# A change to a kernel

A Trainium2 kernel in raw Bass. Each change is traced through the code before it is run; then its result is given, and at the end why.

## The inputs

From the reference program:

~~~python
kernel_name = 'mk_rec_standalone_d1_rec_r8_585824'
_drawn_inputs = setup_inputs
def setup_inputs(seed: int=0):
    np.random.seed(seed)
    _w = jnp.asarray
    def _rec_inputs():
        import jax
        import jax.numpy as jnp
        _rk = jax.random.key(seed)
        r_x = -0.000154596 + 0.999967 * jax.random.normal(jax.random.fold_in(_rk, 1), (2048, 64, 128), jnp.float32)
        return r_x
    r_x = _rec_inputs()
    def _L0_rec_setup():
        import jax, jax.numpy as jnp
        import numpy as np
        B, F, E = (2048, 64, 128)
        ATT_D, HEADS = (32, 4)
        def _split_heads(t):
            b, f, _ = t.shape
            return t.reshape(b, f, HEADS, ATT_D).transpose(2, 0, 1, 3)
        key = jax.random.key(seed)
        k0, k1, k2, k3, k4 = jax.random.split(key, 5)
        return {'x': jax.random.normal(k0, (B, F, E), dtype=jnp.float32), 'W_query': jax.random.normal(k1, (E, ATT_D * HEADS), dtype=jnp.float32) * 0.05, 'W_key': jax.random.normal(k2, (E, ATT_D * HEADS), dtype=jnp.float32) * 0.05, 'W_value': jax.random.normal(k3, (E, ATT_D * HEADS), dtype=jnp.float32) * 0.05, 'W_res': jax.random.normal(k4, (E, ATT_D * HEADS), dtype=jnp.float32) * 0.05}
    _L0_rec_all = _L0_rec_setup()
    _L0_rec_in = {k: v for k, v in _L0_rec_all.items() if k in ('W_query', 'W_key', 'W_value', 'W_res')}
    del _L0_rec_all
    return {'r_x': r_x, 'L0_rec_W_query': _L0_rec_in['W_query'], 'L0_rec_W_key': _L0_rec_in['W_key'], 'L0_rec_W_value': _L0_rec_in['W_value'], 'L0_rec_W_res': _L0_rec_in['W_res']}
def setup_inputs(seed=0):
    import zlib
    import numpy as np
    out = dict(_drawn_inputs(seed))
    spreads = {}
    factors = {}
    for name, (base, spread) in spreads.items():
        noise = np.random.default_rng([zlib.crc32(name.encode()), seed]).standard_normal(out[name].shape)
        drawn = base * np.exp(spread * noise) if base else spread * noise
        out[name] = jnp.asarray(drawn.astype(out[name].dtype))
    for name, factor in factors.items():
        out[name] = (out[name] * factor).astype(out[name].dtype)
    return out
~~~

## The kernel

This version passes the check below.

~~~python
from contextlib import ExitStack
import concourse.bass as bass
from concourse import mybir
F32 = mybir.dt.float32
F32R = mybir.dt.float32r
ALU = mybir.AluOpType
ACT = mybir.ActivationFunctionType
AX_X = mybir.AxisListType.X
P = 128
HEADS = 4
D = 32
F = 64
BLK = 32
PAIRS = 2
SEQS = 2
TILES = 4
HALF = 2
BANK = 512
TOK = TILES * P
HTOK = HALF * P
VW = D + 1
O_AT = TILES * F
RING = 4
def attention_program(nc, x, w_query, w_key, w_value, w_res, out):
    B, _, E = x.shape
    COLS = HEADS * D
    assert E == P and COLS == P and x.shape[1] == F and F * SEQS == P
    N = B // (SEQS * TILES)
    assert N * SEQS * TILES == B and N % RING == 0 and N > 2 * RING
    x_blocks = x.rearrange("(n u s) (g t) (b i) -> n b t (u s g) i", u=TILES, s=SEQS, t=BLK, i=BLK)
    out_bodies = out.rearrange("(n u s) f e -> n (s f) u e", u=TILES, s=SEQS)
    with ExitStack() as ctx:
        def sb(name, shape, dt=F32):
            return ctx.enter_context(nc.sbuf_tensor(name, shape, dt))
        def banks(name, n=1):
            return ctx.enter_context(nc.psum_tensor(name, [P, n * BANK], F32))
        def sem(name):
            return ctx.enter_context(nc.semaphore(name))
        ident = sb("ident", [P, P])
        w_raw = sb("w_raw", [P, 4, COLS])
        w_hi = sb("w_hi", [P, 4, COLS], F32R)
        w_lo = sb("w_lo", [P, 4, COLS], F32R)
        x_in = sb("x_in", [P, 2, TOK])
        x_t = sb("x_t", [P, TOK])
        x_hi = [sb(f"x_hi{n}", [P, TOK], F32R) for n in range(RING)]
        x_lo = [sb(f"x_lo{n}", [P, TOK], F32R) for n in range(RING)]
        y = sb("y", [P, 2, TILES, COLS])
        qk = sb("qk", [P, 2, 2, HTOK])
        vr = [sb(f"vr{n}", [P, 2, 4, HALF, PAIRS, VW]) for n in range(RING)]
        v_diag = [sb(f"v_diag{n}", [P, SEQS, 2, HALF, PAIRS, 2, VW]) for n in range(2)]
        row_max = sb("row_max", [P, HEADS * TILES])
        shifted = [sb(f"shifted{n}", [P, TILES, HEADS, F]) for n in range(2)]
        probs_t = sb("probs_t", [P, 2, HALF * PAIRS, P])
        inv_sum = sb("inv_sum", [P, TILES, HEADS])
        attn = sb("attn", [P, 2, TILES, HEADS, D])
        ps_so = banks("ps_so", HEADS)
        ps_qk, ps_vr, ps_pt = banks("ps_qk"), banks("ps_vr"), banks("ps_pt")
        w_loaded = sem("w_loaded")
        x_loaded = [sem(f"x_loaded{n}") for n in range(2)]
        y_stored = [sem(f"y_stored{n}") for n in range(2)]
        ident_zero, ident_ready = sem("ident_zero"), sem("ident_ready")
        ones_ready, diag_zero = sem("ones_ready"), sem("diag_zero")
        whi_ready, wlo_ready = sem("whi_ready"), sem("wlo_ready")
        xt_done, xhi_ready, xlo_ready = sem("xt_done"), sem("xhi_ready"), sem("xlo_ready")
        s_done, max_ready, shifted_ready = sem("s_done"), sem("max_ready"), sem("shifted_ready")
        v_moved = sem("v_moved")
        o_done, inv_ready, attn_ready, y_ready = sem("o_done"), sem("inv_ready"), sem("attn_ready"), sem("y_ready")
        qk_done, qk_ready = sem("qk_done"), sem("qk_ready")
        vr_done, vr_ready = sem("vr_done"), sem("vr_ready")
        pt_done, pt_ready, sum_ready = sem("pt_done"), sem("pt_ready"), sem("sum_ready")
        block = ctx.enter_context(nc.Block())
        def run(step):
            for i in range(N + 3):
                step(i, i % RING)
        def run_looped(engine, step):
            for i in range(RING):
                step(i, i)
            with engine.Fori(1, N // RING - 1) as ring:
                for n in range(RING):
                    step(ring * RING + n, n)
            for i in range(N - RING, N + 2):
                step(i, i % RING)
        def has(i):
            return not isinstance(i, int) or 0 <= i < N
        def halves(i, a):
            return i * 2 + a + 1
        def dma_count(i, n, each):
            return (i - n % 2) * (8 * each) + 16 * each
        @block.sync
        def _(sp):
            def load(i, n):
                for b in range(E // BLK):
                    sp.dma_start(x_in[b * BLK:(b + 1) * BLK, n % 2].rearrange("t (c i) -> t c i", i=BLK),
                                 x_blocks[i, b]).then_inc(x_loaded[n % 2], 16)
            def step(i, n):
                if has(i + 4):
                    sp.wait_ge(xt_done, i + 3)
                    load(i + 4, n)
                if has(i - 3):
                    sp.wait_ge(y_ready, i - 2)
                    sp.dma_start(out_bodies[i - 3], y[:, (n + 1) % 2]).then_inc(y_stored[(n + 1) % 2], 16)
            for i in range(4):
                if i >= 2:
                    sp.wait_ge(xt_done, i - 1)
                load(i, i)
            run(step)
            for n in range(2):
                sp.wait_ge(y_stored[n], 8 * N)
        @block.gpsimd
        def _(pool):
            def step(i, n):
                if has(i - 2):
                    pool.wait_ge(attn_ready, i - 1)
                    if has(i - 4):
                        pool.wait_ge(y_stored[n % 2], dma_count(i - 4, n, 1))
                    for a in range(2):
                        nc.gpsimd.tensor_tensor(
                            y[:, n % 2, a * HALF:(a + 1) * HALF].rearrange("k t (p j d) -> k j (t p) d", j=2, d=D),
                            attn[:, n % 2, a * HALF:(a + 1) * HALF].rearrange("k t (p j) d -> k j (t p) d", j=2),
                            vr[(n + 2) % RING][:, a, 2:4, :, :, 0:D].rearrange("k j t p d -> k j (t p) d"),
                            ALU.add).then_inc(sum_ready, 1)
                if has(i):
                    pool.wait_ge(vr_ready, halves(i, 1))
                    if has(i - 2):
                        pool.wait_ge(o_done, i - 1)
                    if has(i - 2):
                        pool.wait_ge(sum_ready, halves(i - 2, 1))
                    for j in range(2):
                        for m, seq in enumerate((1 - j, j)):
                            nc.gpsimd.tensor_copy(
                                v_diag[n % 2][j * F:(j + 1) * F, seq, :, :, :, j].rearrange("k a t p d -> k a (t p) d"),
                                vr[n][seq * F:(seq + 1) * F, :, j].rearrange("k a t p d -> k a (t p) d"),
                            ).then_inc(v_moved, 1)
                            if m == 0 or j == 1:
                                pool.wait_ge(v_moved, i * 4 + j * 2 + m + 1)
            nc.gpsimd.memset(ident[:, :], 0.0).then_inc(ident_zero, 1)
            for n in range(RING):
                last = nc.gpsimd.memset(vr[n][:, :, :, :, :, :], 1.0)
            last.then_inc(ones_ready, 1)
            for n in range(2):
                last = nc.gpsimd.memset(v_diag[n][:, :, :, :, :, :, :], 0.0)
            last.then_inc(diag_zero, 1)
            pool.wait_ge(diag_zero, 1)
            pool.wait_ge(ident_zero, 1)
            nc.gpsimd.affine_select(out=ident[:, :], in_=ident[:, :], compare_op=ALU.not_equal, fill=1.0, base=0,
                                    pattern=[[-1, P]], channel_multiplier=1).then_inc(ident_ready, 1)
            run(step)
        @block.tensor
        def _(pe):
            def project_qk(i, n, a):
                pe.wait_ge(xlo_ready, i + 1)
                if a == 1 or has(i - 1):
                    pe.wait_ge(qk_ready, halves(i, a) - 1)
                tok = slice(a * HTOK, (a + 1) * HTOK)
                for w in range(2):
                    ps = ps_qk[:, w * HTOK:(w + 1) * HTOK]
                    nc.tensor.matmul(ps, w_hi[:, w, :], x_hi[n][:, tok], start=True, stop=False)
                    nc.tensor.matmul(ps, w_lo[:, w, :], x_hi[n][:, tok], start=False, stop=False)
                    last = nc.tensor.matmul(ps, w_hi[:, w, :], x_lo[n][:, tok], start=False, stop=True)
                last.then_inc(qk_done, 1)
            def project_vr(i, n, a):
                if a == 1 or has(i - 1):
                    pe.wait_ge(vr_ready, halves(i, a) - 1)
                w_vr_hi = w_hi[:, 2:4, :].rearrange("p w c -> p (w c)")
                w_vr_lo = w_lo[:, 2:4, :].rearrange("p w c -> p (w c)")
                for t in range(HALF):
                    ps = ps_vr[:, t * 2 * COLS:(t + 1) * 2 * COLS]
                    tok = slice((a * HALF + t) * P, (a * HALF + t + 1) * P)
                    nc.tensor.matmul(ps, x_hi[n][:, tok], w_vr_hi, start=True, stop=False)
                    nc.tensor.matmul(ps, x_hi[n][:, tok], w_vr_lo, start=False, stop=False)
                    last = nc.tensor.matmul(ps, x_lo[n][:, tok], w_vr_hi, start=False, stop=True)
                last.then_inc(vr_done, 1)
            def score(i, a):
                for u in range(a * HALF, (a + 1) * HALF):
                    for s in range(SEQS):
                        for h in range(HEADS):
                            b = u % HALF * SEQS + s
                            rows, at = slice(h * D, (h + 1) * D), h * BANK + u * F
                            last = nc.tensor.matmul(
                                ps_so[s * F:(s + 1) * F, at:at + F], qk[rows, a, 0, b * F:(b + 1) * F],
                                qk[rows, a, 1, b * F:(b + 1) * F], start=True, stop=True)
                return last
            def transpose_shifted(i, n, a):
                if a == 1 or has(i - 1):
                    pe.wait_ge(pt_ready, halves(i, a) - 1)
                for t in range(HALF):
                    for p in range(PAIRS):
                        c = t * PAIRS + p
                        pair = shifted[n % 2][:, a * HALF + t, p * 2:p * 2 + 2, :].rearrange("q j f -> q (j f)")
                        last = nc.tensor.transpose(ps_pt[:, c * P:(c + 1) * P], pair, ident[:, :])
                last.then_inc(pt_done, 1)
            def weigh_values(i, n):
                for a in range(2):
                    for t in range(HALF):
                        for p in range(PAIRS):
                            for s in range(SEQS):
                                at = (a * HALF + t) * BANK + O_AT + p * 2 * VW
                                last = nc.tensor.matmul(
                                    ps_so[s * F:(s + 1) * F, at:at + 2 * VW],
                                    probs_t[:, a, t * PAIRS + p, s * F:(s + 1) * F],
                                    v_diag[n % 2][:, s, a, t, p].rearrange("k j d -> k (j d)"), start=True, stop=True)
                last.then_inc(o_done, 1)
            def step(i, n):
                if has(i):
                    if has(i - 1):
                        pe.wait_ge(shifted_ready, i)
                    if has(i - 3):
                        pe.wait_ge(attn_ready, i - 2)
                    pe.wait_ge(qk_ready, halves(i, 0))
                    score(i, 0)
                if has(i - 2):
                    pe.wait_ge(pt_ready, halves(i - 2, 1))
                    pe.wait_ge(v_moved, (i - 2) * 4 + 4)
                    if not has(i):
                        pe.wait_ge(shifted_ready, N)
                        pe.wait_ge(attn_ready, i - 2)
                    weigh_values(i - 2, n)
                if has(i):
                    pe.wait_ge(qk_ready, halves(i, 1))
                    score(i, 1).then_inc(s_done, 1)
                if has(i - 1):
                    pe.wait_ge(shifted_ready, i)
                    transpose_shifted(i - 1, n + 1, 0)
                if has(i + 1):
                    project_qk(i + 1, (n + 1) % RING, 0)
                if has(i):
                    project_vr(i, n, 0)
                if has(i - 1):
                    transpose_shifted(i - 1, n + 1, 1)
                if has(i + 1):
                    project_qk(i + 1, (n + 1) % RING, 1)
                if has(i):
                    project_vr(i, n, 1)
            pe.wait_ge(ident_ready, 1)
            pe.wait_ge(wlo_ready, 1)
            project_qk(0, 0, 0)
            project_qk(0, 0, 1)
            run_looped(pe, step)
        @block.scalar
        def _(act):
            def copy_qk(i, a):
                act.wait_ge(qk_done, halves(i, a))
                if has(i - 1):
                    act.wait_ge(s_done, i)
                nc.scalar.copy(qk[:, a].rearrange("p w t -> p (w t)"), ps_qk[:, :]).then_inc(qk_ready, 1)
            def copy_vr(i, n, a):
                act.wait_ge(vr_done, halves(i, a))
                if has(i - 4):
                    act.wait_ge(v_moved, (i - 4) * 4 + 4)
                    act.wait_ge(sum_ready, halves(i - 4, a))
                nc.scalar.copy(
                    vr[n][:, a, :, :, :, 0:D],
                    ps_vr[:, :].rearrange("k (t j p d) -> k j t p d", t=HALF, j=4, p=PAIRS)).then_inc(vr_ready, 1)
            def clip(i, n):
                act.wait_ge(sum_ready, halves(i, 1))
                nc.scalar.activation(y[:, n].rearrange("k t c -> k (t c)"), y[:, n].rearrange("k t c -> k (t c)"),
                                     ACT.Relu).then_inc(y_ready, 1)
            def exp_pt(i, a):
                act.wait_ge(pt_done, halves(i, a))
                if has(i - 1):
                    act.wait_ge(o_done, i)
                nc.scalar.activation(probs_t[:, a].rearrange("p c q -> p (c q)"), ps_pt[:, :],
                                     ACT.Exp).then_inc(pt_ready, 1)
            def step(i, n):
                if has(i - 3):
                    clip(i - 3, (n + 1) % 2)
                if has(i - 1):
                    exp_pt(i - 1, 0)
                if has(i + 1):
                    copy_qk(i + 1, 0)
                if has(i):
                    copy_vr(i, n, 0)
                if has(i - 1):
                    exp_pt(i - 1, 1)
                if has(i + 1):
                    copy_qk(i + 1, 1)
                if has(i):
                    copy_vr(i, n, 1)
            for w, weight in enumerate((w_query, w_key)):
                act.dma_start(w_raw[:, w, :], weight).then_inc(w_loaded, 16)
            for w, weight in ((2, w_value), (3, w_res)):
                for j in range(2):
                    act.dma_start(w_raw[:, w, j * F:(j + 1) * F].rearrange("e (p d) -> e p d", p=PAIRS),
                                  weight.rearrange("e (p j d) -> e j p d", p=PAIRS, j=2)[:, j]).then_inc(w_loaded, 16)
            act.wait_ge(w_loaded, 96)
            nc.scalar.copy(w_hi[:, :, :], w_raw[:, :, :]).then_inc(whi_ready, 1)
            act.wait_ge(ones_ready, 1)
            copy_qk(0, 0)
            copy_qk(0, 1)
            run(step)
        @block.vector
        def _(dve):
            def split_x(i, n):
                dve.wait_ge(x_loaded[n % 2], dma_count(i, n, 4))
                if has(i - 1):
                    dve.wait_ge(xlo_ready, i)
                nc.vector.transpose(x_t[:, :], x_in[:, n % 2]).then_inc(xt_done, 1)
                dve.wait_ge(xt_done, i + 1)
                if has(i - 4):
                    dve.wait_ge(vr_done, halves(i - 4, 1))
                nc.vector.tensor_copy(x_hi[n][:, :], x_t[:, :]).then_inc(xhi_ready, 1)
                dve.wait_ge(xhi_ready, i + 1)
                nc.vector.tensor_tensor(x_lo[n][:, :], x_t[:, :], x_hi[n][:, :].bitcast(F32),
                                        ALU.subtract).then_inc(xlo_ready, 1)
            def step(i, n):
                bank = ps_so[:, :].rearrange("q (h c) -> q h c", h=HEADS)
                scores = bank[:, :, 0:O_AT].rearrange("q h (u f) -> q h u f", f=F)
                heads = bank[:, :, O_AT:O_AT + HEADS * VW].rearrange("q u (h d) -> q u h d", d=VW)
                if has(i):
                    dve.wait_ge(s_done, i + 1)
                    nc.vector.reduce_max(row_max[:, :].rearrange("q (h u) -> q h u", h=HEADS), scores,
                                         AX_X).then_inc(max_ready, 1)
                    dve.wait_ge(max_ready, i + 1)
                    if has(i - 2):
                        dve.wait_ge(pt_done, halves(i - 2, 1))
                    nc.vector.tensor_tensor(shifted[n % 2][:, :].rearrange("q u h f -> q h u f"), scores,
                                            row_max[:, :].rearrange("q (h u) -> q h u", h=HEADS).unsqueeze(3)
                                            .to_broadcast([P, HEADS, TILES, F]),
                                            ALU.subtract).then_inc(shifted_ready, 1)
                if has(i - 2):
                    dve.wait_ge(o_done, i - 1)
                    nc.vector.reciprocal(inv_sum[:, :, :], heads[:, :, :, D]).then_inc(inv_ready, 1)
                    dve.wait_ge(inv_ready, i - 1)
                    if has(i - 4):
                        dve.wait_ge(sum_ready, halves(i - 4, 1))
                    nc.vector.tensor_tensor(
                        attn[:, n % 2], heads[:, :, :, 0:D],
                        inv_sum[:, :, :].unsqueeze(3).to_broadcast([P, TILES, HEADS, D]),
                        ALU.mult).then_inc(attn_ready, 1)
                if has(i + 2):
                    split_x(i + 2, (n + 2) % RING)
            dve.wait_ge(whi_ready, 1)
            nc.vector.tensor_tensor(w_lo[:, :, :], w_raw[:, :, :], w_hi[:, :, :].bitcast(F32),
                                    ALU.subtract).then_inc(wlo_ready, 1)
            split_x(0, 0)
            split_x(1, 1)
            run(step)
_INS = ["r_x", "L0_rec_W_query", "L0_rec_W_key", "L0_rec_W_value", "L0_rec_W_res"]
def kernel(**inputs):
    import numpy as _np
    import concourse.bacc as _bacc
    from concourse import mybir as _mybir
    from concourse.bass_utils import run_bass_kernel_spmd as _run
    nc = _bacc.Bacc("TRN2", target_bir_lowering=False, num_devices=1)
    arrays, args = {}, []
    for name in _INS:
        a = _np.ascontiguousarray(inputs[name])
        arrays[f"in_{name}_dram"] = a
        args.append(nc.dram_tensor(f"in_{name}_dram", a.shape, _mybir.dt.from_np(a.dtype), kind="ExternalInput").ap())
    shape = inputs["r_x"].shape
    out = nc.dram_tensor("out_0_dram", shape, _mybir.dt.float32, kind="ExternalOutput").ap()
    attention_program(nc, *args, out)
    r = _run(nc, [arrays], core_ids=[0])
    return r.results[0]["out_0_dram"]
~~~

## The check

Each version is built for the chip and then run in the instruction-level simulator with its race detector on. The run must end, and the outputs must be finite and agree with the reference within bounds. A version can fail by a data race, a semaphore race, a deadlock, NaN or inf, wrong values, a read of memory that it has not written, or a refusal by the build. The simulator fills memory that was never written with NaN and refuses most reads of bytes that still belong to an earlier tile.

## Change 1, to the kernel above

~~~diff
--- before.py
+++ after.py
@@ -13,13 +13,14 @@
 BLK = 32
 PAIRS = 2
 SEQS = 2
-TILES = 4
+TILES = 8
 HALF = 2
+GROUPS = TILES // HALF
 BANK = 512
 TOK = TILES * P
-HTOK = HALF * P
+GTOK = HALF * P
+QTOK = BANK
 VW = D + 1
-O_AT = TILES * F
 RING = 4
 def attention_program(nc, x, w_query, w_key, w_value, w_res, out):
     B, _, E = x.shape
@@ -45,16 +46,17 @@
         x_hi = [sb(f"x_hi{n}", [P, TOK], F32R) for n in range(RING)]
         x_lo = [sb(f"x_lo{n}", [P, TOK], F32R) for n in range(RING)]
         y = sb("y", [P, 2, TILES, COLS])
-        qk = sb("qk", [P, 2, 2, HTOK])
-        vr = [sb(f"vr{n}", [P, 2, 4, HALF, PAIRS, VW]) for n in range(RING)]
-        v_diag = [sb(f"v_diag{n}", [P, SEQS, 2, HALF, PAIRS, 2, VW]) for n in range(2)]
+        qk = sb("qk", [P, 2, TOK])
+        vr = [sb(f"vr{n}", [P, 4, GROUPS, HALF, PAIRS, VW]) for n in range(RING)]
+        v_diag = [sb(f"v_diag{n}", [P, SEQS, GROUPS, HALF, PAIRS, 2, VW]) for n in range(2)]
         row_max = sb("row_max", [P, HEADS * TILES])
         shifted = [sb(f"shifted{n}", [P, TILES, HEADS, F]) for n in range(2)]
-        probs_t = sb("probs_t", [P, 2, HALF * PAIRS, P])
+        probs_t = sb("probs_t", [P, GROUPS, HALF * PAIRS, P])
         inv_sum = sb("inv_sum", [P, TILES, HEADS])
         attn = sb("attn", [P, 2, TILES, HEADS, D])
         ps_so = banks("ps_so", HEADS)
-        ps_qk, ps_vr, ps_pt = banks("ps_qk"), banks("ps_vr"), banks("ps_pt")
+        ps_qk, ps_vr = banks("ps_qk"), banks("ps_vr")
+        ps_pt = [banks(f"ps_pt{n}") for n in range(2)]
         w_loaded = sem("w_loaded")
         x_loaded = [sem(f"x_loaded{n}") for n in range(2)]
         y_stored = [sem(f"y_stored{n}") for n in range(2)]
@@ -70,7 +72,7 @@
         pt_done, pt_ready, sum_ready = sem("pt_done"), sem("pt_ready"), sem("sum_ready")
         block = ctx.enter_context(nc.Block())
         def run(step):
-            for i in range(N + 3):
+            for i in range(N + 2):
                 step(i, i % RING)
         def run_looped(engine, step):
             for i in range(RING):
@@ -78,10 +80,12 @@
             with engine.Fori(1, N // RING - 1) as ring:
                 for n in range(RING):
                     step(ring * RING + n, n)
-            for i in range(N - RING, N + 2):
+            for i in range(N - RING, N + 1):
                 step(i, i % RING)
         def has(i):
             return not isinstance(i, int) or 0 <= i < N
+        def upto(i, g):
+            return i * GROUPS + g + 1
         def halves(i, a):
             return i * 2 + a + 1
         def dma_count(i, n, each):
@@ -96,9 +100,9 @@
                 if has(i + 4):
                     sp.wait_ge(xt_done, i + 3)
                     load(i + 4, n)
-                if has(i - 3):
-                    sp.wait_ge(y_ready, i - 2)
-                    sp.dma_start(out_bodies[i - 3], y[:, (n + 1) % 2]).then_inc(y_stored[(n + 1) % 2], 16)
+                if has(i - 2):
+                    sp.wait_ge(y_ready, i - 1)
+                    sp.dma_start(out_bodies[i - 2], y[:, n % 2]).then_inc(y_stored[n % 2], 16)
             for i in range(4):
                 if i >= 2:
                     sp.wait_ge(xt_done, i - 1)
@@ -108,31 +112,39 @@
                 sp.wait_ge(y_stored[n], 8 * N)
         @block.gpsimd
         def _(pool):
-            def step(i, n):
-                if has(i - 2):
-                    pool.wait_ge(attn_ready, i - 1)
-                    if has(i - 4):
-                        pool.wait_ge(y_stored[n % 2], dma_count(i - 4, n, 1))
-                    for a in range(2):
-                        nc.gpsimd.tensor_tensor(
-                            y[:, n % 2, a * HALF:(a + 1) * HALF].rearrange("k t (p j d) -> k j (t p) d", j=2, d=D),
-                            attn[:, n % 2, a * HALF:(a + 1) * HALF].rearrange("k t (p j) d -> k j (t p) d", j=2),
-                            vr[(n + 2) % RING][:, a, 2:4, :, :, 0:D].rearrange("k j t p d -> k j (t p) d"),
-                            ALU.add).then_inc(sum_ready, 1)
-                if has(i):
-                    pool.wait_ge(vr_ready, halves(i, 1))
-                    if has(i - 2):
-                        pool.wait_ge(o_done, i - 1)
-                    if has(i - 2):
-                        pool.wait_ge(sum_ready, halves(i - 2, 1))
-                    for j in range(2):
-                        for m, seq in enumerate((1 - j, j)):
-                            nc.gpsimd.tensor_copy(
-                                v_diag[n % 2][j * F:(j + 1) * F, seq, :, :, :, j].rearrange("k a t p d -> k a (t p) d"),
-                                vr[n][seq * F:(seq + 1) * F, :, j].rearrange("k a t p d -> k a (t p) d"),
-                            ).then_inc(v_moved, 1)
-                            if m == 0 or j == 1:
-                                pool.wait_ge(v_moved, i * 4 + j * 2 + m + 1)
+            def add_residual(i, n):
+                pool.wait_ge(attn_ready, i + 1)
+                if has(i - 2):
+                    pool.wait_ge(y_stored[n % 2], dma_count(i - 2, n, 1))
+                for b in range(2):
+                    tiles, groups = slice(b * TILES // 2, (b + 1) * TILES // 2), slice(b * GROUPS // 2, (b + 1) * GROUPS // 2)
+                    nc.gpsimd.tensor_tensor(
+                        y[:, n % 2, tiles].rearrange("k u (p j d) -> k j (u p) d", j=2, d=D),
+                        attn[:, n % 2, tiles].rearrange("k u (p j) d -> k j (u p) d", j=2),
+                        vr[n][:, 2:4, groups, :, :, 0:D].rearrange("k j a t p d -> k j (a t p) d"),
+                        ALU.add).then_inc(sum_ready, 1)
+            def move_values(i, n, b):
+                groups = slice(b * GROUPS // 2, (b + 1) * GROUPS // 2)
+                pool.wait_ge(vr_ready, upto(i, b * 2 + 1))
+                if has(i - 2):
+                    pool.wait_ge(o_done, i - 1)
+                if b == 1 and has(i - 1):
+                    pool.wait_ge(sum_ready, halves(i - 1, 1))
+                for j in range(2):
+                    for m, seq in enumerate((1 - j, j)):
+                        nc.gpsimd.tensor_copy(
+                            v_diag[n % 2][j * F:(j + 1) * F, seq, groups, :, :, j].rearrange("k a t p d -> k (a t p) d"),
+                            vr[n][seq * F:(seq + 1) * F, j, groups].rearrange("k a t p d -> k (a t p) d"),
+                        ).then_inc(v_moved, 1)
+                        if m == 0 or j == 1:
+                            pool.wait_ge(v_moved, i * 8 + b * 4 + j * 2 + m + 1)
+            def step(i, n):
+                if has(i):
+                    move_values(i, n, 0)
+                if has(i - 1):
+                    add_residual(i - 1, (n + 3) % RING)
+                if has(i):
+                    move_values(i, n, 1)
             nc.gpsimd.memset(ident[:, :], 0.0).then_inc(ident_zero, 1)
             for n in range(RING):
                 last = nc.gpsimd.memset(vr[n][:, :, :, :, :, :], 1.0)
@@ -147,20 +159,18 @@
             run(step)
         @block.tensor
         def _(pe):
-            def project_qk(i, n, a):
+            def project_qk(i, n, m, g):
                 pe.wait_ge(xlo_ready, i + 1)
-                if a == 1 or has(i - 1):
-                    pe.wait_ge(qk_ready, halves(i, a) - 1)
-                tok = slice(a * HTOK, (a + 1) * HTOK)
-                for w in range(2):
-                    ps = ps_qk[:, w * HTOK:(w + 1) * HTOK]
-                    nc.tensor.matmul(ps, w_hi[:, w, :], x_hi[n][:, tok], start=True, stop=False)
-                    nc.tensor.matmul(ps, w_lo[:, w, :], x_hi[n][:, tok], start=False, stop=False)
-                    last = nc.tensor.matmul(ps, w_hi[:, w, :], x_lo[n][:, tok], start=False, stop=True)
-                last.then_inc(qk_done, 1)
+                if m + g > 0 or has(i - 1):
+                    pe.wait_ge(qk_ready, upto(i, m * 2 + g) - 1)
+                tok = slice(g * QTOK, (g + 1) * QTOK)
+                nc.tensor.matmul(ps_qk[:, :], w_hi[:, m, :], x_hi[n][:, tok], start=True, stop=False)
+                nc.tensor.matmul(ps_qk[:, :], w_lo[:, m, :], x_hi[n][:, tok], start=False, stop=False)
+                nc.tensor.matmul(ps_qk[:, :], w_hi[:, m, :], x_lo[n][:, tok], start=False,
+                                 stop=True).then_inc(qk_done, 1)
             def project_vr(i, n, a):
-                if a == 1 or has(i - 1):
-                    pe.wait_ge(vr_ready, halves(i, a) - 1)
+                if a > 0 or has(i - 1):
+                    pe.wait_ge(vr_ready, upto(i, a) - 1)
                 w_vr_hi = w_hi[:, 2:4, :].rearrange("p w c -> p (w c)")
                 w_vr_lo = w_lo[:, 2:4, :].rearrange("p w c -> p (w c)")
                 for t in range(HALF):
@@ -170,31 +180,30 @@
                     nc.tensor.matmul(ps, x_hi[n][:, tok], w_vr_lo, start=False, stop=False)
                     last = nc.tensor.matmul(ps, x_lo[n][:, tok], w_vr_hi, start=False, stop=True)
                 last.then_inc(vr_done, 1)
-            def score(i, a):
-                for u in range(a * HALF, (a + 1) * HALF):
+            def score(i):
+                for u in range(TILES):
                     for s in range(SEQS):
                         for h in range(HEADS):
-                            b = u % HALF * SEQS + s
                             rows, at = slice(h * D, (h + 1) * D), h * BANK + u * F
-                            last = nc.tensor.matmul(
-                                ps_so[s * F:(s + 1) * F, at:at + F], qk[rows, a, 0, b * F:(b + 1) * F],
-                                qk[rows, a, 1, b * F:(b + 1) * F], start=True, stop=True)
-                return last
+                            tok = slice((u * SEQS + s) * F, (u * SEQS + s + 1) * F)
+                            last = nc.tensor.matmul(ps_so[s * F:(s + 1) * F, at:at + F], qk[rows, 0, tok],
+                                                    qk[rows, 1, tok], start=True, stop=True)
+                last.then_inc(s_done, 1)
             def transpose_shifted(i, n, a):
-                if a == 1 or has(i - 1):
-                    pe.wait_ge(pt_ready, halves(i, a) - 1)
+                if a >= 2 or has(i - 1):
+                    pe.wait_ge(pt_ready, upto(i, a) - 2)
                 for t in range(HALF):
                     for p in range(PAIRS):
                         c = t * PAIRS + p
                         pair = shifted[n % 2][:, a * HALF + t, p * 2:p * 2 + 2, :].rearrange("q j f -> q (j f)")
-                        last = nc.tensor.transpose(ps_pt[:, c * P:(c + 1) * P], pair, ident[:, :])
+                        last = nc.tensor.transpose(ps_pt[a % 2][:, c * P:(c + 1) * P], pair, ident[:, :])
                 last.then_inc(pt_done, 1)
             def weigh_values(i, n):
-                for a in range(2):
+                for a in range(GROUPS):
                     for t in range(HALF):
                         for p in range(PAIRS):
                             for s in range(SEQS):
-                                at = (a * HALF + t) * BANK + O_AT + p * 2 * VW
+                                at = a * BANK + (t * PAIRS + p) * 2 * VW
                                 last = nc.tensor.matmul(
                                     ps_so[s * F:(s + 1) * F, at:at + 2 * VW],
                                     probs_t[:, a, t * PAIRS + p, s * F:(s + 1) * F],
@@ -202,80 +211,101 @@
                 last.then_inc(o_done, 1)
             def step(i, n):
                 if has(i):
+                    if has(i - 2):
+                        pe.wait_ge(attn_ready, i - 1)
                     if has(i - 1):
                         pe.wait_ge(shifted_ready, i)
-                    if has(i - 3):
-                        pe.wait_ge(attn_ready, i - 2)
-                    pe.wait_ge(qk_ready, halves(i, 0))
-                    score(i, 0)
-                if has(i - 2):
-                    pe.wait_ge(pt_ready, halves(i - 2, 1))
-                    pe.wait_ge(v_moved, (i - 2) * 4 + 4)
-                    if not has(i):
-                        pe.wait_ge(shifted_ready, N)
-                        pe.wait_ge(attn_ready, i - 2)
-                    weigh_values(i - 2, n)
-                if has(i):
-                    pe.wait_ge(qk_ready, halves(i, 1))
-                    score(i, 1).then_inc(s_done, 1)
-                if has(i - 1):
-                    pe.wait_ge(shifted_ready, i)
+                    pe.wait_ge(qk_ready, upto(i, 3))
+                    score(i)
+                else:
+                    pe.wait_ge(shifted_ready, N)
+                    pe.wait_ge(attn_ready, i - 1)
+                if has(i - 1):
                     transpose_shifted(i - 1, n + 1, 0)
                 if has(i + 1):
-                    project_qk(i + 1, (n + 1) % RING, 0)
+                    project_qk(i + 1, (n + 1) % RING, 0, 0)
+                if has(i - 1):
+                    transpose_shifted(i - 1, n + 1, 1)
                 if has(i):
                     project_vr(i, n, 0)
                 if has(i - 1):
-                    transpose_shifted(i - 1, n + 1, 1)
-                if has(i + 1):
-                    project_qk(i + 1, (n + 1) % RING, 1)
+                    transpose_shifted(i - 1, n + 1, 2)
+                if has(i + 1):
+                    project_qk(i + 1, (n + 1) % RING, 0, 1)
+                if has(i - 1):
+                    transpose_shifted(i - 1, n + 1, 3)
                 if has(i):
                     project_vr(i, n, 1)
+                if has(i + 1):
+                    project_qk(i + 1, (n + 1) % RING, 1, 0)
+                if has(i - 1):
+                    pe.wait_ge(v_moved, (i - 1) * 8 + 8)
+                    if has(i):
+                        pe.wait_ge(shifted_ready, i + 1)
+                    pe.wait_ge(pt_ready, upto(i - 1, 3))
+                    weigh_values(i - 1, n + 1)
+                if has(i + 1):
+                    project_qk(i + 1, (n + 1) % RING, 1, 1)
+                if has(i):
+                    project_vr(i, n, 2)
+                    project_vr(i, n, 3)
             pe.wait_ge(ident_ready, 1)
             pe.wait_ge(wlo_ready, 1)
-            project_qk(0, 0, 0)
-            project_qk(0, 0, 1)
+            for m in range(2):
+                for g in range(2):
+                    project_qk(0, 0, m, g)
             run_looped(pe, step)
         @block.scalar
         def _(act):
-            def copy_qk(i, a):
-                act.wait_ge(qk_done, halves(i, a))
+            def copy_qk(i, m, g):
+                act.wait_ge(qk_done, upto(i, m * 2 + g))
                 if has(i - 1):
                     act.wait_ge(s_done, i)
-                nc.scalar.copy(qk[:, a].rearrange("p w t -> p (w t)"), ps_qk[:, :]).then_inc(qk_ready, 1)
+                nc.scalar.copy(qk[:, m, g * QTOK:(g + 1) * QTOK], ps_qk[:, :]).then_inc(qk_ready, 1)
             def copy_vr(i, n, a):
-                act.wait_ge(vr_done, halves(i, a))
+                act.wait_ge(vr_done, upto(i, a))
                 if has(i - 4):
-                    act.wait_ge(v_moved, (i - 4) * 4 + 4)
-                    act.wait_ge(sum_ready, halves(i - 4, a))
+                    act.wait_ge(v_moved, (i - 4) * 8 + 8)
+                    act.wait_ge(sum_ready, halves(i - 4, 1))
                 nc.scalar.copy(
-                    vr[n][:, a, :, :, :, 0:D],
+                    vr[n][:, :, a, :, :, 0:D],
                     ps_vr[:, :].rearrange("k (t j p d) -> k j t p d", t=HALF, j=4, p=PAIRS)).then_inc(vr_ready, 1)
             def clip(i, n):
                 act.wait_ge(sum_ready, halves(i, 1))
-                nc.scalar.activation(y[:, n].rearrange("k t c -> k (t c)"), y[:, n].rearrange("k t c -> k (t c)"),
+                nc.scalar.activation(y[:, n % 2].rearrange("k t c -> k (t c)"), y[:, n % 2].rearrange("k t c -> k (t c)"),
                                      ACT.Relu).then_inc(y_ready, 1)
             def exp_pt(i, a):
-                act.wait_ge(pt_done, halves(i, a))
+                act.wait_ge(pt_done, upto(i, a))
                 if has(i - 1):
                     act.wait_ge(o_done, i)
-                nc.scalar.activation(probs_t[:, a].rearrange("p c q -> p (c q)"), ps_pt[:, :],
+                nc.scalar.activation(probs_t[:, a].rearrange("p c q -> p (c q)"), ps_pt[a % 2][:, :],
                                      ACT.Exp).then_inc(pt_ready, 1)
             def step(i, n):
-                if has(i - 3):
-                    clip(i - 3, (n + 1) % 2)
                 if has(i - 1):
                     exp_pt(i - 1, 0)
                 if has(i + 1):
-                    copy_qk(i + 1, 0)
+                    copy_qk(i + 1, 0, 0)
+                if has(i - 1):
+                    exp_pt(i - 1, 1)
                 if has(i):
                     copy_vr(i, n, 0)
                 if has(i - 1):
-                    exp_pt(i - 1, 1)
-                if has(i + 1):
-                    copy_qk(i + 1, 1)
+                    exp_pt(i - 1, 2)
+                if has(i + 1):
+                    copy_qk(i + 1, 0, 1)
+                if has(i - 1):
+                    exp_pt(i - 1, 3)
                 if has(i):
                     copy_vr(i, n, 1)
+                if has(i + 1):
+                    copy_qk(i + 1, 1, 0)
+                if has(i - 2):
+                    clip(i - 2, n)
+                if has(i + 1):
+                    copy_qk(i + 1, 1, 1)
+                if has(i):
+                    copy_vr(i, n, 2)
+                    copy_vr(i, n, 3)
             for w, weight in enumerate((w_query, w_key)):
                 act.dma_start(w_raw[:, w, :], weight).then_inc(w_loaded, 16)
             for w, weight in ((2, w_value), (3, w_res)):
@@ -285,55 +315,65 @@
             act.wait_ge(w_loaded, 96)
             nc.scalar.copy(w_hi[:, :, :], w_raw[:, :, :]).then_inc(whi_ready, 1)
             act.wait_ge(ones_ready, 1)
-            copy_qk(0, 0)
-            copy_qk(0, 1)
+            for m in range(2):
+                for g in range(2):
+                    copy_qk(0, m, g)
             run(step)
         @block.vector
         def _(dve):
-            def split_x(i, n):
+            def transpose_x(i, n):
                 dve.wait_ge(x_loaded[n % 2], dma_count(i, n, 4))
                 if has(i - 1):
                     dve.wait_ge(xlo_ready, i)
                 nc.vector.transpose(x_t[:, :], x_in[:, n % 2]).then_inc(xt_done, 1)
                 dve.wait_ge(xt_done, i + 1)
                 if has(i - 4):
-                    dve.wait_ge(vr_done, halves(i - 4, 1))
+                    dve.wait_ge(vr_done, upto(i - 4, 3))
                 nc.vector.tensor_copy(x_hi[n][:, :], x_t[:, :]).then_inc(xhi_ready, 1)
+            def rest_of_x(i, n):
                 dve.wait_ge(xhi_ready, i + 1)
                 nc.vector.tensor_tensor(x_lo[n][:, :], x_t[:, :], x_hi[n][:, :].bitcast(F32),
                                         ALU.subtract).then_inc(xlo_ready, 1)
-            def step(i, n):
-                bank = ps_so[:, :].rearrange("q (h c) -> q h c", h=HEADS)
-                scores = bank[:, :, 0:O_AT].rearrange("q h (u f) -> q h u f", f=F)
-                heads = bank[:, :, O_AT:O_AT + HEADS * VW].rearrange("q u (h d) -> q u h d", d=VW)
-                if has(i):
-                    dve.wait_ge(s_done, i + 1)
-                    nc.vector.reduce_max(row_max[:, :].rearrange("q (h u) -> q h u", h=HEADS), scores,
-                                         AX_X).then_inc(max_ready, 1)
-                    dve.wait_ge(max_ready, i + 1)
-                    if has(i - 2):
-                        dve.wait_ge(pt_done, halves(i - 2, 1))
-                    nc.vector.tensor_tensor(shifted[n % 2][:, :].rearrange("q u h f -> q h u f"), scores,
-                                            row_max[:, :].rearrange("q (h u) -> q h u", h=HEADS).unsqueeze(3)
-                                            .to_broadcast([P, HEADS, TILES, F]),
-                                            ALU.subtract).then_inc(shifted_ready, 1)
-                if has(i - 2):
-                    dve.wait_ge(o_done, i - 1)
-                    nc.vector.reciprocal(inv_sum[:, :, :], heads[:, :, :, D]).then_inc(inv_ready, 1)
-                    dve.wait_ge(inv_ready, i - 1)
-                    if has(i - 4):
-                        dve.wait_ge(sum_ready, halves(i - 4, 1))
-                    nc.vector.tensor_tensor(
-                        attn[:, n % 2], heads[:, :, :, 0:D],
-                        inv_sum[:, :, :].unsqueeze(3).to_broadcast([P, TILES, HEADS, D]),
-                        ALU.mult).then_inc(attn_ready, 1)
+            def shift_scores(i, n):
+                scores = ps_so[:, :].rearrange("q (h u f) -> q h u f", h=HEADS, f=F)
+                dve.wait_ge(s_done, i + 1)
+                nc.vector.reduce_max(row_max[:, :].rearrange("q (h u) -> q h u", h=HEADS), scores,
+                                     AX_X).then_inc(max_ready, 1)
+                dve.wait_ge(max_ready, i + 1)
+                if has(i - 2):
+                    dve.wait_ge(pt_done, upto(i - 2, 3))
+                nc.vector.tensor_tensor(shifted[n % 2][:, :].rearrange("q u h f -> q h u f"), scores,
+                                        row_max[:, :].rearrange("q (h u) -> q h u", h=HEADS).unsqueeze(3)
+                                        .to_broadcast([P, HEADS, TILES, F]),
+                                        ALU.subtract).then_inc(shifted_ready, 1)
+            def normalize(i, n):
+                heads = ps_so[:, :].rearrange("q (a c) -> q a c", c=BANK)[:, :, 0:HALF * HEADS * VW]
+                heads = heads.rearrange("q a (m d) -> q a m d", d=VW)
+                inv = inv_sum[:, :, :].rearrange("q (a t) h -> q a (t h)", t=HALF)
+                dve.wait_ge(o_done, i + 1)
+                nc.vector.reciprocal(inv, heads[:, :, :, D]).then_inc(inv_ready, 1)
+                dve.wait_ge(inv_ready, i + 1)
+                if has(i - 2):
+                    dve.wait_ge(sum_ready, halves(i - 2, 1))
+                nc.vector.tensor_tensor(
+                    attn[:, n % 2].rearrange("q (a t) h d -> q a (t h) d", t=HALF), heads[:, :, :, 0:D],
+                    inv.unsqueeze(3).to_broadcast([P, GROUPS, HALF * HEADS, D]),
+                    ALU.mult).then_inc(attn_ready, 1)
+            def step(i, n):
+                if has(i):
+                    shift_scores(i, n)
                 if has(i + 2):
-                    split_x(i + 2, (n + 2) % RING)
+                    transpose_x(i + 2, (n + 2) % RING)
+                if has(i - 1):
+                    normalize(i - 1, n + 1)
+                if has(i + 2):
+                    rest_of_x(i + 2, (n + 2) % RING)
             dve.wait_ge(whi_ready, 1)
             nc.vector.tensor_tensor(w_lo[:, :, :], w_raw[:, :, :], w_hi[:, :, :].bitcast(F32),
                                     ALU.subtract).then_inc(wlo_ready, 1)
-            split_x(0, 0)
-            split_x(1, 1)
+            for i in range(2):
+                transpose_x(i, i)
+                rest_of_x(i, i)
             run(step)
 _INS = ["r_x", "L0_rec_W_query", "L0_rec_W_key", "L0_rec_W_value", "L0_rec_W_res"]
 def kernel(**inputs):
~~~

### Trace

1. Hunks in order.
- Constants: `TILES` 4→8, `GROUPS`=4, `GTOK`, `QTOK`=512; `O_AT` goes.
- Buffers: `qk` [P,2,1024], `vr` [P,4,4,2,2,33], `v_diag` and `probs_t` by group, `ps_pt` now two banks.
- Loops: `run` to N+2, the `run_looped` tail to N+1, new `upto`.
- sync: stores body i-2 instead of i-3.
- gpsimd: `move_values` in two halves around `add_residual(i-1)`; `v_moved` counts 8 per body.
- tensor: `project_qk` by (m,g), whole `score`, four transposes, `weigh_values(i-1)`.
- scalar: four `copy_qk`, four `copy_vr`, four `exp_pt`, `clip(i-2)`.
- vector: `split_x` cut in two, `shift_scores`, `normalize(i-1)`.

2. Space. PSUM: `ps_so` 4 + `ps_qk` 1 + `ps_vr` 1 + `ps_pt` 2 = 8 banks, exactly the memory. SBUF bytes per partition: ident 512, weights 6144, `x_in` 8192, `x_t` 4096, `x_hi`+`x_lo` 32768, `y` 8192, `qk` 8192, `vr` 4×8448=33792, `v_diag` 2×8448=16896, `shifted` 16384, `probs_t` 8192, `attn` 8192, `row_max`+`inv_sum` 256. The sum is 151808, well below the roughly 208 KiB usable.

3. Trip counts. N = 2048/16 = 128, a multiple of 4. The tensor queue runs 0..3, then ring 1..30 (bodies 4..123), then 124..128. `weigh_values(127)` falls in step 128. Inside the loop `has` is always true, and i+1 ≤ 124 makes that correct. Other queues run 0..129: `clip(127)` and store 127 fall in step 129, `add_residual(127)` in 128. Each `y_stored` gets 64×16 = 1024 = `8 * N`.

4. Scores against PSUM. `at = h * BANK + u * F`, u to 7, so each bank is filled to 512 columns. Different row tiles h write different banks. Is old content of `ps_so` still needed? Score(i) waits `attn_ready, i - 1` (normalize through i-2) and `shifted_ready, i` (scores i-1 taken). Body 5: 4 and 5. `weigh_values(i-1)` overwrites scores(i) at columns 0..263 of each bank; `pe.wait_ge(shifted_ready, i + 1)` precedes it. At i=128 the `else` waits 128 and 127, which closes the tail as well. Normalize(i-1) reads before score(i+1), which waits `attn_ready ≥ i`.

5. `ps_pt` pairs. The transpose of (i-1,a) waits `upto(i-1, a) - 2`. For body 1: a=0 waits 3, so exp of (0,2), the last user of bank 0, has finished; a=1 waits 4, releasing bank 1. For body 0, a=2 waits 1 and a=3 waits 2. `if a >= 2 or has(i - 1)` skips only virgin banks.

6. `ps_qk` and `qk`. Tensor order is (0,0),(0,1),(1,0),(1,1), and the scalar queue is the same; each projection waits the previous copy, `upto(i, m * 2 + g) - 1`. The output is 512 fp32 columns, one bank. `qk` is single-buffered: does a copy for i+1 hit a running score(i)? `act.wait_ge(s_done, i)` with argument i+1 asks for i+1 increments, hence score(i) done. Column order is (u s f), and `tok` uses (u*2+s)*64, which agrees.

7. `vr`. `copy_vr` writes `vr[n][:, :, a, :, :, 0:D]`, shape [P,4,2,2,32], from the PSUM view `k j t p d` of the same shape. Output steps are 528, then t and p folding at 33, then 1: three free dims, within the four step/count pairs of an operand. Ring reuse waits `v_moved` 8(i-4)+8 and `sum_ready` 2(i-4)+2, all readers of body i-4. The ones column comes from the memset behind `ones_ready`.

8. `v_diag`. The copy reads `vr[n][seq rows, j, groups]` as (a t p) d and writes steps 66 for (a t p): a=264, t=132, p=66, foldable. Half 0 needs groups 0,1: `upto(i,1)`. Half 1 needs `upto(i,3)`. Reuse after two bodies waits `o_done, i - 1`, i.e. weigh(i-2). Counts in body 0: waits at 1, 3, 4, then 5, 7, 8; weigh(0) wants 8. GpSimd cores are not ordered by program order, but no copy reads what another Pool instruction wrote beyond the initial memset of `v_diag`, waited by `diag_zero`, and `vr`, whose ones memset the scalar queue awaits before any `vr_ready`.

9. Residual sum. `y` view (u p): u step 128, p step 64, [2,8,32]; `attn` the same; `vr` (a t p) step 33, j step 528, also [2,8,32]. Tiles 0..3 pair with groups 0..1. Slot parity: the argument (n+3)%4 is body i-1's. `y` reuse waits `dma_count(i-2, n, 1)` of that body; for body 2 it is 16, one finished store.

10. Output heads. Columns (t*2+p)*66 + j*33 + d equal (t*4+h)*33 + d, and `heads` uses m=8 by 33 over 264 columns. `inv` and `attn` fold (t h) in the same order. Values land where they belong. `attn` reuse waits `sum_ready, halves(i - 2, 1)`. `inv_sum` reuse: reciprocal(i) waits `o_done`, behind score(i+1), which waited `attn_ready ≥ i`.

11. x path. `x_t` is rewritten after `xlo_ready, i`. `x_hi[n]` is rewritten after `vr_done upto(i-4,3)`; earlier projections of that body finished too, as matmuls complete in program order. `x_lo[n]` follows via `xhi_ready`. `x_in` reload i+4 waits `xt_done, i + 3`. The row max is rewritten only after `s_done`, which sits behind `shifted_ready`.

12. Can a cycle arise? Take middle step i. Weigh(i-1) needs moves(i-1), exp(i-1,3), shift(i). Moves(i-1,1) needs V3(i-1) and add(i-2), which needs normalize(i-2) after weigh(i-2), tensor step i-1. Shift(i) needs rest_of_x(i+1), vector step i-1, behind normalize(i-2), and `pt_done` of i-2. All lie earlier. Scalar `clip(i-2)` needs add(i-2), in Pool step i-1, after moves(i-1,0), which needs only V0,V1 of i-1; its store slot needs store i-4, sync step i-2. Scalar order otherwise mirrors tensor order. Exp(i-1,0) needs `o_done ≥ i-1`, weigh(i-2), issued in the previous tensor step. Vector `transpose_x(i+2)` before normalize(i-1) needs load(i+2), from sync step i-2, whose preceding store wait is clip(i-5). No cycle closes.

13. Start. Step 0: qk_ready 4 comes from the four prologue copies; project(1) needs `xlo_ready` 2 from the prologue. Step 1: weigh(0) needs `v_moved` 8, reached without `sum_ready` since body -1 does not exist. It proceeds.

14. Weighing: no fault was found. The riskiest access is `weigh_values(i-1)` writing over the score columns; `pe.wait_ge(shifted_ready, i + 1)` together with the `attn_ready, i - 1` wait at the step's head closes it. The forecast is a pass.

Verdict before the run: it passes the check (chance of passing: 91 in 100).

### Result

The version passed the check. It also gave the right result on a Trainium2 chip.

## Why change 1 passed

A near version failed with a data race:

~~~text
RaceCondition: Serialization hazard (Pool instruction with Q7 core 4 reading SBUF partitions 64-79 then Pool instruction with Q7 core 0 reading SBUF partitions 64-79): the earlier instruction is Pool instruction #27 and engine Pool is only synchronized with Pool instructions through #25 when the current instruction issues; two Q7 cores both reading, or both writing, the same 16 SBUF partitions at the same time can corrupt data and hang the Pool engine (seen on trn2 hardware). Make the Pool engine wait for the earlier instruction's completion before it issues the current one.
Earlier instruction:
[cut]
~~~

From that version to this one:

~~~diff
--- before.py
+++ after.py
@@ -129,4 +129,6 @@
                 if has(i - 2):
                     pool.wait_ge(o_done, i - 1)
+                if b == 1 and has(i - 1):
+                    pool.wait_ge(sum_ready, halves(i - 1, 1))
                 for j in range(2):
                     for m, seq in enumerate((1 - j, j)):
~~~

The easiest place to break was the hand-over on Pool from `add_residual(i - 1, ...)` to `move_values(i, n, 1)`. The adds cover all 128 partitions, so core 4 reads partitions 64-79. The next copy, with `j` = 0, `m` = 0, `seq` = 1, reads `vr[n][seq * F:(seq + 1) * F, ...]`, partitions 64 to 127. Cores are counted from the operand's start, so there core 0 reads 64-79.

The rule comes from the message: two Q7 cores both reading, or both writing, the same 16 partitions at the same time can corrupt data and hang Pool. The skill's GPSIMD page adds that consecutive Pool instructions are no barrier between cores.

The near version lacked only `pool.wait_ge(sum_ready, halves(i - 1, 1))`. Its message names core 4, then core 0, both reading 64-79, with Pool synchronized only through #25 although the earlier instruction is #27. The message's instructions are cut, but the copies cover 64 partitions and use cores 0-3 only, so in the step loop a read by core 4 is an add's. Two instructions past the last `v_moved` wait is the second add, and the reader after it is this first copy. With the line, both adds have completed before the copy issues.

The other hand-over is closed too: `move_values(i, n, 0)` ends with a `v_moved` wait for its last copy. The kernel before the change had `pool.wait_ge(sum_ready, halves(i - 2, 1))` between its adds and copies.

The trace in hindsight. The forecast was right, but no step closed the decisive Pool risk. Step 8 came nearest: it tested stale data between Pool instructions, not two cores reading the same partitions. Step 12 used the wait only as a deadlock edge ("add(i-2)"), and step 14 named another access as riskiest.

Step 8 lists "the initial memset of `v_diag`" among what the copies read, which is false: copies only write `v_diag`. The other item of its list, the ones memset of `vr`, is what they do read from Pool.

Step 12: moves(i-1,0) "needs only V0,V1 of i-1" is false. It also waits `o_done` ≥ i-2, that is weigh(i-3), an earlier tensor step, so no cycle follows.

The byte sum of 151808 and the trip counts recount correctly. The pass settles the step 12 deadlock question for this build.

To carry over. When Pool instructions with different start partitions are interleaved, map each operand's partitions to Q7 cores from its own start. Where two cores meet on the same 16 partitions, both reading or both writing, look for a completion wait or an explicit drain between the instructions.
